# A change to a kernel

A Trainium2 kernel in raw Bass. Each change is traced through the code before it is run; then its result is given, and at the end why.

## The inputs

From the reference program:

~~~python
kernel_name = 'mk_gps_d2_gnn_r16_e6b60b'
~~~

The reference program's inputs, by name, type and shape:

~~~text
x: float32 [6250, 256]
src: int32 [100000]
dst: int32 [100000]
edge_attr_10: float32 [100000, 10]
edge_attr_4: float32 [100000, 4]
L0_gnn_W1: float32 [256, 1024]
L0_gnn_b1: float32 [1024]
L0_gnn_gamma: float32 [1024]
L0_gnn_beta: float32 [1024]
L0_gnn_W2: float32 [1024, 256]
L0_gnn_b2: float32 [256]
L0_mix_w_norm1: float32 [256]
L0_mix_w_qkv: float32 [256, 768]
L0_mix_w_out: float32 [256, 256]
L0_mix_b_out: float32 [256]
L0_mix_w_norm2: float32 [256]
L0_ffn_router_w1: float32 [256, 128]
L0_ffn_router_b1: float32 [128]
L0_ffn_router_w2: float32 [128, 6]
L0_ffn_router_b2: float32 [6]
L0_ffn_expert_w1: float32 [6, 256, 256]
L0_ffn_expert_b1: float32 [6, 256]
L0_ffn_expert_w2: float32 [6, 256, 256]
L0_ffn_expert_b2: float32 [6, 256]
L0_ffn_expert_w3: float32 [6, 256, 256]
L0_ffn_expert_b3: float32 [6, 256]
L1_gnn_w_00_0: float32 [64, 64]
L1_gnn_w_11_0: float32 [64, 64]
L1_gnn_w_01_1: float32 [64, 64]
L1_gnn_w_10_1: float32 [64, 64]
L1_gnn_fc_w1: float32 [10, 64]
L1_gnn_fc_w2: float32 [64, 1]
L1_mix_Wqkv: float32 [1536, 256]
L1_mix_Wout: float32 [256, 512]
L1_mix_bout: float32 [256]
L1_ffn_Wr: float32 [256, 8]
L1_ffn_br: float32 [8]
L1_ffn_W1: float32 [8, 256, 512]
L1_ffn_b1: float32 [8, 512]
L1_ffn_W2: float32 [8, 512, 256]
L1_ffn_b2: float32 [8, 256]
L1_ffn_gamma: float32 [256]
L1_ffn_beta: float32 [256]
~~~

## The kernel

This version passes the check below. Parts that the changes do not touch are left out, as marked.

~~~python
import math
from contextlib import ExitStack
import concourse.bass as bass
from concourse import mybir
F32 = mybir.dt.float32
I32 = mybir.dt.int32
U32 = mybir.dt.uint32
ALU = mybir.AluOpType
ACT = mybir.ActivationFunctionType
AX = mybir.AxisListType.X
ds = bass.ds
N, D, E = 6250, 256, 100000
P = 128
TN = 125
BN = 2 * TN
NB = N // BN
DC = D // P
WIN = 48
NPAD = N + WIN
CUT = 112
NTILE = -(-E // P)
NG = NTILE // 2
# ... lines 23 to 32 left out
MUL = 64
SPREAD = 4.0
SPAN = 2 * P * N / E * (1 + 4.5 / math.sqrt(2 * P))
JOB = 2 * P
# ... lines 37 to 42 left out
RB = 20
# ... lines 44 to 47 left out
        self.sem, self.names, self.at = sem, names, 0
    def done(self, ins, name):
        assert self.names[self.at % len(self.names)] == name, (self.names, self.at, name)
        self.at += 1
        ins.then_inc(self.sem, 1)
    def wait(self, eng, i, name):
        value = i * len(self.names) + self.names.index(name) + 1
        if not isinstance(value, int) or value > 0:
            eng.wait_ge(self.sem, value)
class Landing:
# ... lines 58 to 61 left out
    def start_rows(self, e, dst, src, u):
        for part in (slice(0, CUT), slice(CUT, TN)):
            e.dma_start(dst[part], src[part]).then_inc(self.sems[u], 16)
    def wait(self, eng, u, h):
        value = 16 * self.per * (h + 1)
        if not isinstance(value, int) or value > 0:
            eng.wait_ge(self.sems[u], value)
# ... lines 69 to 90 left out
def gps_kernel(nc, A, out):
# ... lines 92 to 98 left out
    class Phase:
# ... lines 100 to 109 left out
        def sem(self, name):
            self.sems.append(nc.alloc_semaphore(name=f"{self.name}_{name}"))
# ... lines 112 to 124 left out
    with top:
        ps = top.enter_context(nc.psum_tensor("ps", [P, 8, 512], F32))
# ... lines 127 to 167 left out
        s_held = {engine: sem(f"held_{engine}") for engine in ("DVE", "PE", "Pool")}
# ... lines 169 to 184 left out
        def timeline(n_steps, *plans):
            starts = [({s: i for i, s in enumerate(when)}, stages) for when, stages in plans]
            for s in range(n_steps):
                for at, stages in starts:
                    for fn, lag in stages:
                        if s - lag in at:
                            fn(at[s - lag])
# ... lines 192 to 199 left out
        NT, full = 2 * NB, 96
        MEETS = [(int(reach(k * P, -1)) // TN, min(int(reach(min(k * P + P, E) - 1, 1)), N - 1) // TN)
                 for k in range(NTILE)]
        OPENS = [min(k for k in range(NTILE) if MEETS[k][0] <= b <= MEETS[k][1]) for b in range(NT)]
        CLOSES = [max(k for k in range(NTILE) if MEETS[k][0] <= b <= MEETS[k][1]) for b in range(NT)]
        WINS = [min(WIN, 4 * math.ceil((2 * SPAN * min((2 * g + 2) * P / E, 1.0) + 3) / 4)) for g in range(NG)]
        with Phase("p0") as ph:
# ... lines 207 to 235 left out
            with nc.Block() as block:
# ... lines 237 to 304 left out
                def _(e):
# ... lines 306 to 356 left out
                    wide = base[:, :].unsqueeze(2).broadcast_to([P, NG, 2])
# ... lines 358 to 380 left out
        with Phase("p3f") as ph:
            rows = ph.sb("rows", [TN, NT, D])
            lft = ph.sb("lft", [P, NTILE])
            now = ph.sb("now", [P, 1], I32)
            got = ph.sb("got", [P, D])
# ... lines 386 to 388 left out
            s_rows, s_hot, s_sum, s_add = (ph.sem(n) for n in ("rows", "hot", "sum", "add"))
            s_idx, s_pe, s_dve, s_chain, s_own, s_end = (ph.sem(n) for n in ("idx", "go_pe", "go_dve", "chain", "own", "end"))
            with nc.Block() as block:
                @block.sync
                def _(e):
                    some = e.value_load(flag0[0:1, 0:1], min_val=0, max_val=E)
                    with e.If(some > 0):
                        e.wait_ge(s_tables, 3 * 16)
                        e.dma_start(lft[:, :], left_d).then_inc(s_own, 16)
                        e.dma_start(rows[:, :, :], xn_d[0:N, :].rearrange("(t p) f -> p t f", p=TN)).then_inc(s_own, 16)
# ... lines 399 to 423 left out
                            e.sem_inc(s_held["PE"], 1)
# ... lines 425 to 465 left out
        def copies(n):
            return max(1, P // n)
        def one_hot(e, to, offsets, w=WIN):
            return e.tensor_tensor(to, iota[:, 0:w].unsqueeze(1).broadcast_to([P, 2, w]),
                                   offsets.unsqueeze(2).broadcast_to([P, 2, w]), ALU.is_equal)
        FOLD = [b for b in range(RB, NT, RB)]
# ... lines 472 to 474 left out
        with Phase("g1") as ph:
            GB, HR, SR, LEAD, AR = 12, 7, 2, 10, 4
            got = ph.sb("got", [P, 2 * GB, D])
# ... lines 478 to 527 left out
            parts = ph.sb("parts", [P, 4, MUL])
# ... lines 529 to 536 left out
            s_w, s_w1, s_c, s_z, s_d, s_v, s_bn, s_ws, s_set, s_var, s_inv, s_parts, s_wz, s_wm = (
                ph.sem(n) for n in ("w", "w1", "c", "z", "d", "v", "bn", "ws", "set", "var", "inv", "parts", "wz", "wm"))
            landed = ph.landing("got", GB, 2)
            ready = ph.steps("ready", "hot")
            summed = ph.steps("summed", "sums")
            own_in = ph.landing("own", SR, 2)
            added = ph.steps("added", "add")
# ... lines 544 to 567 left out
            hsum = ph.steps("hsum", "xb", "h")
# ... lines 569 to 585 left out
            TILES = range(NTILE)
            GROUPS = every(1, 2, NG)
            QKV = every(0, 12, NB)
            MIX = [QKV[-1] + 23]
            ATT = every(MIX[0], 9, NT)
# ... lines 591 to 603 stand in the diff
                    e.dma_start(wqkv[:, :, :], chunked(A["L0_mix_w_qkv"])).then_inc(s_w, 16)
                    e.dma_start(wn1[:, :], A["L0_mix_w_norm1"].rearrange("(c p) -> p c", p=P),
                                allow_slow_non_contiguous=True).then_inc(s_w, 16)
                    consts = [(wout[:, :, :], chunked(A["L0_mix_w_out"])),
# ... lines 608 to 640 left out
                    def load_rest(i):
                        for k, name in enumerate(("00_0", "11_0", "01_1", "10_1")):
                            for half in (LO, HI):
                                e.dma_start(parts[half, k, :], A[f"L1_gnn_w_{name}"]).then_inc(s_parts, 16)
# ... lines 645 to 663 left out
                    timeline(LAST_STEP, ([u - 10 for u in UPS], [(load_own, 0)]), ([WTS[-1] + 8], [(load_edges, 0)]),
                             (QKV, [(load_xn, 0), (store_q, 20)]), (ATT, [(store_att, 27), (load_att, 0)]),
                             (UPS, [(store_h, 10)]), ([40], [(load_rest, 0)]))
# ... lines 667 to 672 left out
                def _(e):
                    e.memset(v1[:, :, :, P:P + HD0], 1.0).then_inc(s_one, 1)
                    e.memset(eps[:, :], 1e-6).then_inc(s_eps, 1)
                    def gather(k):
                        if k % 2 == 0:
                            summed.wait(e, k // 2 - GB, "sums")
# ... lines 679 to 699 left out
                def _(e):
# ... lines 701 to 705 left out
                    def acts_kv(t):
                        def stage(i):
# ... lines 708 to 712 left out
                            acts.done(e.activation(v1[:, t, :, 0:P], ps[0:TN, 6 + t, D:2 * D].rearrange("p (c n) -> p c n", c=DC),
                                                   ACT.Copy), f"v{t}")
                        return stage
                    def acts_q(i):
                        proj.wait(e, i, "q")
                        feat.wait(e, i - 1, "q")
                        bank = ps[:, 5, 0:2 * BN].rearrange("p (c n) -> p c n", c=DC)
                        acts.done(e.activation(eq[:, :, :], bank, ACT.Exp), "eq")
                        acts.done(e.activation(rq[:, :, :], bank, ACT.Relu), "rq")
# ... lines 722 to 739 left out
                    def zero(b):
                        formed.wait(e, (b - RB) // 2, "h")
                        pads = [ring[:, :, RING1:RING1 + WIN]] if b % RB == 0 else []
                        for part in (*pads, ring[:, :, cols(b)]):
                            ins = e.activation(part, iota[:, 0:1].unsqueeze(2).broadcast_to([P, DC, part.shape[2]]), ACT.Copy)
                        blank.done(ins, "zero")
                    def copy_up(q):
                        def stage(i):
# ... lines 748 to 750 left out
                            upcopy.done(e.activation(hid[:, i % 2, 2 * q:2 * q + 2, :],
                                                     ps[:, 5 + (4 * i + q) % 2, 0:2 * BN].rearrange("p (k n) -> p k n", k=2),
                                                     ACT.Copy), str(q))
                        return stage
                    def copy_emb(i):
                        eturn.wait(e, i, "turn")
                        hidden.wait(e, i - 2, "hid")
                        ecopy.done(e.activation(embT[:, i % 2, :], ps[0:UU * K1, 2, 0:P], ACT.Copy), "embT")
# ... lines 759 to 763 left out
                    timeline(LAST_STEP,
                             (ZERO, [(zero, 0)]), (EDGE, [(do_silu, 7), (copy_emb, 3)]),
                             (QKV, [(acts_q, 18), (acts_kv(1), 16), (acts_kv(0), 14), (copy_xr, 10)]),
                             (ATT, [(one_plus, 22), (root, 17), (square, 15)]),
                             (UPS, [(copy_up(3), 8), (copy_up(2), 7), (copy_up(1), 6), (copy_up(0), 5)]))
                @block.vector
                def _(e):
# ... lines 771 to 776 left out
                    def message_maps(i):
                        e.wait_ge(s_wz, 1)
                        e.wait_ge(s_parts, 8 * 16)
                        for slot, half, k, factor, m in MAPS:
                            to = wm[half, slot, 0:MUL] if m == 0 else wm[half, slot, MUL + m - 1:D:3]
                            e.tensor_scalar(to, parts[half, k, :], ALPHA * factor, None, ALU.mult).then_inc(s_wm, 1)
                    def make_hot(g):
                        w = WINS[g]
                        summed.wait(e, g - HR, "sums")
# ... lines 786 to 799 stand in the diff
                        up.wait(e, i - 2, "3")
                        added.wait(e, CLOSES[2 * i + 1] // 2, "add")
                        if 2 * i in FOLD:
                            to = ring[:, :, cols(2 * i)][:, :, 0:WIN]
                            folded.done(e.tensor_tensor(to, to, ring[:, :, RING1:RING1 + WIN], ALU.add), "pad")
                            folded.wait(e, FOLD.index(2 * i), "pad")
# ... lines 806 to 845 left out
                    def divide(i):
                        dens.wait(e, i, "den")
                        outs.wait(e, i - 1, "out")
                        bank = ps[:, 3, 0:2 * TN].rearrange("p (c n) -> p c n", c=DC)
                        zs.done(e.tensor_scalar(den[:, :, :], bank, 1e-6, None, ALU.add), "eps")
# ... lines 851 to 854 left out
                    def add_xb(i):
                        a_in.wait(e, i % AR, i // AR)
                        hsum.done(e.tensor_tensor(xa[:, i % AR, :], xa[:, i % AR, :], bout[:, :], ALU.add), "xb")
                    def add_h(i):
                        xp_out.wait(e, i % AR, i // AR - 1)
                        outs.wait(e, i, "out")
                        hsum.wait(e, i, "xb")
# ... lines 862 to 890 left out
                    def stats(q):
                        def stage(i):
                            upcopy.wait(e, i, str(q))
                            for c in (2 * q, 2 * q + 1):
                                ins = e.bn_stats(hst[:, c, i, :], hid[:, i % 2, c, :])
# ... lines 896 to 902 stand in the diff
                             (ATT, [(finish, 24), (invert, 19), (add_h, 13), (divide, 9), (add_xb, 8)]),
                             (UPS, [(stats(3), 10), (stats(2), 9), (stats(1), 8), (stats(0), 7)]),
                             (WTS, [(copy_weights, 3)]), (EDGE, [(radial, 9)]), ([EDGE[-1]], [(scale_chunk, 13)]))
                    stat.wait(e, NB - 1, "3")
# ... lines 907 to 922 left out
                @block.tensor
                def _(e):
                    def sums(g):
# ... lines 926 to 935 stand in the diff
                                              start=(j == 0), stop=(j == 1))
                        summed.done(mm, "sums")
                    def turn_x(i):
# ... lines 939 to 1090 left out
                e.sem_inc(s_held["DVE"], 1)
# ... lines 1092 to 1127 left out
        with Phase("p5") as ph:
# ... lines 1129 to 1139 left out
            before = ph.sb("before", [TN, TN])
# ... lines 1141 to 1163 left out
            done = ph.sb("done", [P, NJ, NE0])
# ... lines 1165 to 1177 left out
            sums1 = ph.steps("sums", "b2", "x1")
            ln = RowNorm(ph, "ln", ("f0", "f1"))
            turn = ph.steps("turn", "turn")
            copied = ph.steps("copied", "cols")
# ... lines 1182 to 1199 left out
            with nc.Block() as block:
                @block.sync
                def _(e):
# ... lines 1203 to 1209 left out
                    def load(i, u, h):
                        down.wait(e, i - 2, "rows")
# ... lines 1212 to 1217 left out
                    def pad_rows(at, b):
                        rows = jobs_d[ds(at, JOB), :].rearrange("(t p) f -> p t f", t=2)
                        e.dma_start(rows[:, :, 0:D], blank[:, :, :]).then_inc(s_pad, 16)
                        e.dma_start(rows[:, :, D:RW], pad[:, b, :, :]).then_inc(s_pad, 16)
# ... lines 1222 to 1255 left out
                def _(e):
                    e.wait_ge(s_w, 80)
                    e.wait_ge(s_w2, 16)
                    def rows(i, u, h):
# ... lines 1260 to 1267 left out
                    def turned(i, u, h):
                        ln.norm.wait(e, i, "f1")
                        copied.wait(e, i - 1, "cols")
# ... lines 1271 to 1276 left out
                    def router(i, u, h):
                        copied.wait(e, i, "cols")
# ... lines 1279 to 1338 left out
                def _(e):
# ... lines 1340 to 1342 left out
                    def wide(x, n):
# ... lines 1344 to 1353 left out
                    def x1_of(i, u, h):
                        down.wait(e, i, "rows")
# ... lines 1356 to 1452 left out
        with Phase("p6") as ph:
            WB, XB, YB, ZB = 3, 4, 4, 3
# ... lines 1455 to 1461 left out
            to = ph.sb("to", [P, YB, 2], I32)
# ... lines 1463 to 1474 left out
            copied = ph.steps("copied", "x")
            up = [ph.steps(n, "mm") for n in ("a", "b", "c")]
# ... lines 1477 to 1484 left out
            with nc.Block() as block:
                @block.sync
                def _(e):
                    def load(j, u, h):
                        turn.wait(e, j - XB, "x")
                        ids.wait(e, j - XB, "to")
# ... lines 1491 to 1537 left out
                def _(e):
                    def turn_x(j, u, h):
                        x_in.wait(e, j % XB, j // XB)
                        copied.wait(e, j - 1, "x")
# ... lines 1542 to 1546 left out
                    def layer(k, src):
                        def stage(j, u, h):
                            if k == 0:
                                weights.wait(e, j, "w")
                                copied.wait(e, j, "x")
                            else:
                                act[k - 1].wait(e, j, "c1")
                            act[k].wait(e, j - 2, "c1")
# ... lines 1555 to 1561 left out
                    def layer_c(j, u, h):
                        act[1].wait(e, j, "c1")
# ... lines 1564 to 1571 left out
                    def turned(i, u, h):
                        ln.norm.wait(e, i, "v1")
                        mcopied.wait(e, i - 2, "T")
                        if i == 0:
                            copied.wait(e, NJ - 1, "x")
# ... lines 1577 to 1596 left out
                def _(e):
# ... lines 1598 to 1603 left out
                    def address(j, u, h):
                        x_in.wait(e, j % XB, j // XB)
                        y_out.wait(e, j % YB, j // YB - 1)
                        ids.done(e.tensor_scalar(goes[:, j % YB, :], xr[:, j % XB, :, D + 1], job_rank[:, j:j + 1], float(N),
                                                 ALU.not_equal, ALU.mult), "goes")
                        ids.wait(e, j, "goes")
                        ids.done(e.tensor_tensor(to[:, j % YB, :], goes[:, j % YB, :], xr[:, j % XB, :, D], ALU.add), "to")
# ... lines 1611 to 1641 left out
        layer0.close()
        SL, WK, IC = 7, 4 * WIN, H1 * HD1 // P
        INNER = H1 * HD1
        def weighted(e, to, hot, weights, j, w=WIN):
# ... lines 1646 to 1653 stand in the diff
                to = ps[:, bank, at:at + r * n].rearrange("p (r n) -> p r n", r=r)
                at += r * n
                for j in range(2):
                    mm = e.matmul(to, rows[j][:, c * P:(c + 1) * P],
# ... lines 1658 to 1665 stand in the diff
            msg = ph.sb("msg", [P, SL, NW * WIN])
            left = ph.sb("left", [P, NG, 2])
            now = ph.sb("now", [P, 2], I32)
            got = ph.sb("got", [P, 2, D])
            hot = ph.sb("hot", [P, 2, WIN])
            wide = ph.sb("wide", [P, SL * TN])
            hotw = wide[:, 0:2 * WK].rearrange("p (j n) -> p j n", j=2)
            start = ph.sb("start", [P, 1])
            off = ph.sb("off", [P, 2])
            x2 = got[0:TN, 0, :]
            mt = wide[:, :].rearrange("p (k n) -> p k n", k=SL)
            w1b = ph.sb("w1b", [2 * K1, 2, C1])
            w2r = wide[:, 2 * WK + P:2 * WK + P + C1]
            emb = ph.sb("emb", [P, 2, K1])
            embT = wide[0:2 * K1, 2 * WK:2 * WK + P]
            hs = hotw[:, 0, 0:2 * C1].rearrange("p (j c) -> p j c", j=2)
            hwr = hotw[:, 1, 0:2 * C1].rearrange("p (j c) -> p j c", j=2)
            rad = ph.sb("rad", [P, 2])
            wr = ph.sb("wr", [P, 2, 4])
            s_l, s_rows, s_hot, s_sum, s_add = (ph.sem(n) for n in ("l", "rows", "hot", "sum", "add"))
# ... lines 1686 to 1688 left out
            with nc.Block() as block:
# ... lines 1690 to 1709 left out
                def _(e):
                    some = e.value_load(flag0[0:1, 0:1], min_val=0, max_val=E)
                    with e.If(some > 0):
                        e.memset(w1b[:, :, :], 0.0).then_inc(s_wz, 1)
                        e.wait_ge(s_pad, 32)
                        with e.Fori(0, NG) as g:
                            e.tensor_copy(now[:, :], idx[:, ds(g * 2, 2)]).then_inc(s_idx, 1)
                            e.wait_ge(s_idx, 1)
                            for j in range(2):
                                e.indirect_dma_start(got[:, j, :], None, xm_d, bass.IndirectOffsetOnAxis(
# ... lines 1720 to 1730 left out
                def _(e):
                    some = e.value_load(flag0[0:1, 0:1], min_val=0, max_val=E)
                    with e.If(some > 0):
                        with e.Fori(0, NG) as g:
                            e.wait_ge(s_eT, 1)
                            e.activation(embT[:, :], ps[0:2 * K1, 2, 0:P], ACT.Copy).then_inc(s_ec, 1)
# ... lines 1737 to 1742 left out
                def _(e):
                    some = e.value_load(flag0[0:1, 0:1], min_val=0, max_val=E)
                    with e.If(some > 0):
                        e.wait_ge(s_l, 16 * 4 + 1)
                        with e.Fori(0, NG) as g:
                            e.wait_ge(s_rows, g * 48 + 48)
                            e.sem_inc(s_held["PE"], 1)
# ... lines 1750 to 1754 left out
                            with e.Fori(0, NW) as w:
                                e.wait_ge(s_add, w + 1)
                                e.wait_ge(s_hot, w + 1)
                                edge_sums(e, 0, [got[:, j, :] for j in range(2)], hotw).then_inc(s_sum, 1)
# ... lines 1759 to 1767 left out
                def _(e):
                    some = e.value_load(flag0[0:1, 0:1], min_val=0, max_val=E)
                    wt = wts[:, 0:NTILE, :].rearrange("p (g j) k -> p g j k", j=2)
                    with e.If(some > 0):
                        e.memset(msg[:, :, :], 0.0).then_inc(s_l, 1)
                        e.wait_ge(s_l, 16 * 4 + 1)
                        with e.Fori(0, NG) as g:
# ... lines 1775 to 1784 left out
                            e.memset(start[:, :], -float(WIN)).then_inc(s_chain, 1)
                            with e.Fori(0, NW) as w:
                                e.wait_ge(s_chain, w * 3 + 1)
                                e.tensor_scalar(start[:, :], start[:, :], float(WIN), None, ALU.add).then_inc(s_chain, 1)
# ... lines 1789 to 1794 left out
                                weighted(e, hotw, hot, wr, 0)
                                weighted(e, hotw, hot, wr, 1).then_inc(s_hot, 1)
                                e.wait_ge(s_sum, w + 1)
                                to = msg[:, :, ds(w * WIN, WIN)]
                                e.tensor_tensor(to, to, sums_of(0),
# ... lines 1800 to 1802 left out
                        e.sem_inc(s_go, 1)
                        with e.Fori(0, NT) as i:
                            e.tensor_copy(mt[:, :, :], msg[:, :, ds(i * TN, TN)]).then_inc(s_mt, 1)
                            e.wait_ge(s_x2, i * 16 + 16)
# ... lines 1807 to 1813 stand in the diff
            hot = ph.sb("hot", [P, HR, 2, WIN])
            hotw = ph.sb("hotw", [P, HR, 2, WK])
            rel = ph.sb("rel", [P, NG, 2])
            base = ph.sb("base", [1, NG], I32)
# ... lines 1818 to 1844 left out
            xb = half[0:TN, 2 * XI * D:(2 * XI + XB) * D].rearrange("p (u f) -> p u f", u=XB)
            x3 = half[0:TN, (2 * XI + XB) * D:(2 * XI + XB + XR) * D].rearrange("p (u f) -> p u f", u=XR)
            f3 = ph.sb("f3", [TN, FR, D])
            f3T = ph.sb("f3T", [P, FR, DC, TN])
# ... lines 1849 to 1851 left out
            landed = ph.landing("got", GB, 2)
            ready = ph.steps("ready", "hot", "hotw")
            ready1 = ph.steps("ready1", "hotw")
# ... lines 1855 to 1862 left out
            summed = ph.steps("summed", "sums")
            added = ph.steps("added", "add")
# ... lines 1865 to 1876 left out
            f_out, t_out = (ph.landing(n, FR) for n in ("fo", "to"))
            rows = ph.steps("rows", "rows")
            biased = ph.steps("biased", "xb")
            sums3 = ph.steps("sums", "x3")
            ln = RowNorm(ph, "ln", ("f",), tiles=1, bufs=XR)
            turn = ph.steps("turn", "turn")
            copied = ph.steps("copied", "c0", "c1")
            GROUPS = every(FIRST, 1, NG)
            UNITS = [(n, v) for n in range(1, NCH) for v in range(NV)]
            RAD = [FIRST + 4 + P // 2 * (n - 1) + 13 * v // 4 for n, v in UNITS]
            CHUNKS = [RAD[NV * n + NV - 1] for n in range(NCH - 1)]
            for n in range(1, NCH):
                assert CHUNKS[n - 1] + 12 <= FIRST + P // 2 * n + 1
            KV = every(FIRST + 6, 4, NT)
# ... lines 1891 to 1905 stand in the diff
                @block.sync
                def _(e):
                    for to, src in ((rel[:, :, :].rearrange("p g j -> p (g j)"), rel_d), (base[:, :], base_d)):
                        e.dma_start(to, src).then_inc(s_in, 16)
# ... lines 1910 to 1927 left out
                    def load(i):
                        if i == 0:
                            dots.wait(e, NT - 1, "dots")
                        rows.wait(e, i - XI, "rows")
# ... lines 1932 to 1934 left out
                        biased.wait(e, i - XI, "xb")
                        x_in.start(e.dma_start(x2[:, i % XI, :], tile_of(x2_d, i)), i % XI)
                    def store_x3(i):
                        sums3.wait(e, i, "x3")
                        x_out.start(e.dma_start(tile_of(x3_d, i), x3[:, i % XR, :]), i % XR)
                    def store_f3(i):
                        ln.norm.wait(e, i, "f")
                        f_out.start(e.dma_start(tile_of(f3_d, i), f3[:, i % FR, :]), i % FR)
                    def store_f3T(i):
                        copied.wait(e, i, "c1")
                        t_out.start(e.dma_start(f3T_d[i], f3T[:, i % FR, :, :].rearrange("p c n -> p (c n)")), i % FR)
                    timeline(LAST_STEP, (CHUNKS[:-1], [(lambda i: load_emb(i + 2), 2)]), (KV, [(load_kv, 0)]), ([FIRST], [(load_rest, 0)]),
                             (P9, [(load, 0), (store_x3, 6)]), (F3, [(store_f3, 1), (store_f3T, 4)]))
                    for s, n in ((x_out, XR), (f_out, FR), (t_out, FR)):
# ... lines 1949 to 1953 left out
                def _(e):
                    e.memset(w1b[:, :, :], 0.0).then_inc(s_wz, 1)
                    def gather(g):
                        summed.wait(e, g - GB, "sums")
                        e.sem_inc(s_held["Pool"], 1)
                        for j in range(2):
                            landed.start(e.indirect_dma_start(
                                got[:, 2 * (g % GB) + j, :], None, xm_d,
                                bass.IndirectOffsetOnAxis(ap=idx[:, 2 * g + j:2 * g + j + 1], axis=0)), g % GB)
# ... lines 1963 to 1972 left out
                    timeline(LAST_STEP, (GROUPS, [(gather, 0)]), ([FIRST + 8], [(mask, 0)]), (PAIRS, [(roots, 15)]))
                @block.scalar
                def _(e):
                    def zero(b):
                        rows.wait(e, b - RB, "rows")
                        to = ring[:, :, cols(b)]
                        pads = [ring[:, :, RING1:RING1 + WIN]] if b % RB == 0 else []
                        for part in (*pads, to):
                            ins = e.activation(part, iota[:, 0:1].unsqueeze(2).broadcast_to([P, SL, part.shape[2]]), ACT.Copy)
                        blank.done(ins, "zero")
                    def square(i):
                        sizes.wait(e, i - 1, "sum")
                        dots.wait(e, i - 2, "dots")
                        for q, bank, name in ((0, KB[i % 2], "k"), (H1, V, "v")):
                            proj.wait(e, i, name)
                            squares.done(e.activation(sq[:, q:q + H1, :].rearrange("p h d -> p (h d)"), ps[0:TN, bank, :],
                                                      ACT.Square), name)
                        squares.done(e.activation(v1[:, i % 2, :], ps[0:TN, V, :], ACT.Copy), "copy")
                    def roots(i):
                        sizes.wait(e, i, "prod")
                        kn.wait(e, i - 2, "k")
                        kroot.done(e.activation(rs[:, i % 2, :], pr[:, i % 2, :], ACT.Sqrt), "root")
                    def copy(i):
# ... lines 1996 to 2002 stand in the diff
                        ready.wait(e, g, "hot")
                        scaled.wait(e, n - 1, "wr")
                        summed.wait(e, g - HR, "sums")
                        w = WINS[g]
                        for m in range(4):
                            ins = e.activation(hotw[:, u, 1, m * w:(m + 1) * w], hot[:, u, 1, 0:w], ACT.Copy,
                                               scale=chunk(n)[:, k, m:m + 1])
                        ready1.done(ins, "hotw")
                    def copy_emb(i):
                        eturn.wait(e, i, "turn")
                        hidden.wait(e, i - 2, "hid")
                        ecopy.done(e.activation(embT[:, i % 2, :], ps[0:UU * K1, 2, 0:P], ACT.Copy), "embT")
# ... lines 2015 to 2020 left out
                    timeline(LAST_STEP, (GROUPS, [(weigh, 3)]), (RAD, [(do_silu, 7), (copy_emb, 3)]), (ZERO, [(zero, 0)]),
                             (KV, [(square, 5), (roots, 8)]), (F3, [(copy, 2)]))
                @block.vector
                def _(e):
# ... lines 2025 to 2031 left out
                    def make_hot(g):
                        if g == 0:
                            e.wait_ge(s_in, 32)
                        summed.wait(e, g - HR, "sums")
                        u = g % HR
                        w = WINS[g]
# ... lines 2038 to 2041 left out
                        ready.done(weighted(e, hotw[:, u, :, :], hot[:, u, :, 0:w], chunk(n)[:, k:k + 2, :], 0, w), "hotw")
# ... lines 2043 to 2056 left out
                    def scale_weights(i):
                        n = i + 1
                        rturn.wait(e, i, "T")
                        ready1.wait(e, P // 2 * (n - 1) - 1, "hotw")
                        k = min(P, NTILE - n * P)
                        scaled.done(e.tensor_tensor(wr[:, n % 2, 0:k, :], wts[:, n * P:n * P + k, :],
# ... lines 2063 to 2076 stand in the diff
                        to = ring[:, :, at:at + WIN]
                        folded.done(e.tensor_tensor(to, to, ring[:, :, RING1:RING1 + WIN], ALU.add), "pad")
                    def size(i):
                        u = i % 2
# ... lines 2081 to 2108 left out
                    def add_bias(i):
# ... lines 2110 to 2112 left out
                        sums3.wait(e, i - XB, "x3")
                        biased.done(e.tensor_tensor(xb[:, i % XB, :], x2[:, i % XI, :], bout[:, :], ALU.add), "xb")
                    def x3_of(i):
                        r = i % XR
# ... lines 2117 to 2123 stand in the diff
                        ln.root.wait(e, i // 2, "root")
# ... lines 2125 to 2131 stand in the diff
                             (F3, [(f3_of, 0)]), (P9, [(x3_of, 5), (add_bias, 3)]))
                @block.tensor
                def _(e):
                    def sums(g):
# ... lines 2136 to 2144 stand in the diff
                            e.wait_ge(e_in, 16 * sum(len(chunk_rows(m)) for m in range(1, n + 1)))
                            scaled.wait(e, n - 2, "wr")
                        ecopy.wait(e, i - 1, "embT")
                        eturn.done(e.transpose(ps[0:UU * K1, 2, 0:P], emb[:, v * UU * K1:(v + 1) * UU * K1], ident[:, :]), "turn")
# ... lines 2149 to 2159 left out
                    def project(i):
# ... lines 2161 to 2163 left out
                        for bank, name, at in ((KB[i % 2], "k", 0), (V, "v", INNER)):
# ... lines 2165 to 2168 left out
                            for c in range(DC):
                                mm = e.matmul(ps[0:TN, bank, :], kT[:, i % 2, c, :], wkv[:, c, at:at + INNER],
# ... lines 2171 to 2192 left out
                                              start=(j == 0), stop=(j == IC - 1))
                        mm.then_inc(s_m, 1)
                    def product(i):
# ... lines 2196 to 2203 stand in the diff
                        if i in FOLD:
                            folded.wait(e, FOLD.index(i), "pad")
                        for k in range(SL):
                            mm = e.matmul(to, ring[:, k, cols(i)], wm[:, k, :], start=False, stop=(k == SL - 1))
# ... lines 2208 to 2216 stand in the diff
                             (KV, [(products, 11), (project, 3)]), (MIX, [(mix_wo, 1), (mix_wq, 3)]), (F3, [(turned, 1)]),
                             (P9, [(product, 4)]))
        with Phase("p11") as ph:
            FC = F1 // P
# ... lines 2221 to 2336 left out
            f3T = ph.sb("f3T", [P, 2, 2, DC * TN])
            hid = ph.sb("hid", [P, 2, 2, FC, BN])
            f3 = ph.sb("f3", [TN, 2, 2, D])
            x3 = ph.sb("x3", [TN, 2, 2, D])
# ... lines 2341 to 2343 left out
            BANKS = [f"{q}" for q in range(FC)]
# ... lines 2345 to 2347 left out
            sums = ph.steps("sums", "bias", "z")
            ln = RowNorm(ph, "ln", ("n0", "n1"))
            fin = ph.steps("fin", "beta", "gamma", "out")
            with nc.Block() as block:
                @block.sync
                def _(e):
                    def load_columns(i, u, h):
                        up.wait(e, i - 2, BANKS[-1])
                        c_in.start(e.dma_start(f3T[:, u, :, :], f3T_d[ds(i * 2, 2), :, :].rearrange("t p n -> p t n")), u)
                    def load_rows(i, u, h):
                        sums.wait(e, i - 2, "bias")
# ... lines 2359 to 2368 left out
                def _(e):
                    def layer_up(i, u, h):
                        c_in.wait(e, u, h)
                        for q in range(FC):
                            act.wait(e, i - 1, BANKS[q])
# ... lines 2374 to 2380 left out
                    def layer_down(i, u, h):
                        sums.wait(e, i - 2, "z")
                        act.wait(e, i, BANKS[-1])
# ... lines 2384 to 2391 left out
                def _(e):
                    def gelu(i, u, h):
                        down.wait(e, i - 2, "rows")
                        for q in range(FC):
                            up.wait(e, i, BANKS[q])
# ... lines 2397 to 2406 left out
                def _(e):
                    def both(x):
                        return x[:, :].unsqueeze(1).broadcast_to([TN, 2, D])
                    def residual(i, u, h):
# ... lines 2411 to 2413 left out
                        down.wait(e, i, "rows")
                        sums.wait(e, i, "bias")
                        sums.done(e.tensor_tensor(z[:, u, :, :], ps[0:TN, 4 + u, :].rearrange("p (t f) -> p t f", t=2),
                                                  z[:, u, :, :], ALU.add), "z")
                        sums.wait(e, i, "z")
# ... lines 2419 to 2455 left out
~~~

## The check

Each version is built for the chip and then run in the instruction-level simulator with its race detector on. The run must end, and the outputs must be finite and agree with the reference within bounds. A version can fail by a data race, a semaphore race, a deadlock, NaN or inf, wrong values, a read of memory that it has not written, or a refusal by the build. The simulator fills memory that was never written with NaN and refuses most reads of bytes that still belong to an earlier tile.

## Change 1, to the kernel above

~~~diff
--- before.py
+++ after.py
@@ -591,13 +591,16 @@
             WTS = every(90, 20, ST)
             UPS = []
             for i in range(NB):
-                UPS.append(max(GROUPS[CLOSES[2 * i + 1] // 2] + LEAD + 2, QKV[-1] + 20 if i == 0 else UPS[-1] + 8))
+                UPS.append(max(GROUPS[CLOSES[2 * i + 1] // 2] + LEAD + 5, QKV[-1] + 20 if i == 0 else UPS[-1] + 8))
             ZERO = [b if b < RB else UPS[(b - RB) // 2] + 3 + b % 2 for b in range(NT)]
             for b in range(RB, NT):
                 assert ZERO[b] < GROUPS[OPENS[b - 1] // 2] + LEAD, b
             EDGE = every(QKV[-1] + 40, 4, NV)
-            LAST_STEP = max(NTILE + LEAD + 6, UPS[-1] + 16, ATT[-1] + 36, WTS[-1] + 8)
+            LAST_STEP = max(NTILE + LEAD + 8, UPS[-1] + 16, ATT[-1] + 36, WTS[-1] + 8)
             ORDER = (1, 0, 2, 3)
+            ADDS = [GROUPS[g] + LEAD + 5 - g % 2 for g in range(NG)]
+            def sums_at(g):
+                return ps[:, g // 2 % 2, g % 2 * D:(g % 2 + 1) * D]
             with nc.Block() as block:
                 @block.sync
                 def _(e):
@@ -786,14 +789,14 @@
                         ready.done(one_hot(e, hot[:, g % HR, :, 0:w], rel[:, g, :], w), "hot")
                     def accumulate(g):
                         at = e.value_load(base_i[0:1, g:g + 1], min_val=0, max_val=RING1 - 1)
-                        summed.wait(e, g, "sums")
+                        summed.wait(e, min(g | 1, NG - 1), "sums")
                         added.wait(e, g - 1, "add")
                         reach = min(REACH[g] + 1, NT - 1)
                         if g == 0 or reach > min(REACH[g - 1] + 1, NT - 1):
                             blank.wait(e, reach, "zero")
                         w = WINS[g]
                         to, n = ring[:, :, ds(at, w)], copies(w) * w
-                        added.done(e.tensor_tensor(to, to, ps[:, g % 2, 0:DC * n].rearrange("p (c n) -> p c n", c=DC)[:, :, 0:w],
+                        added.done(e.tensor_tensor(to, to, sums_at(g)[:, 0:DC * n].rearrange("p (c n) -> p c n", c=DC)[:, :, 0:w],
                                                    ALU.add), "add")
                     def form_h(i):
                         hturn.wait(e, i, "T")
@@ -896,7 +899,7 @@
                             stat.done(ins, str(q))
                         return stage
                     timeline(LAST_STEP,
-                             (GROUPS, [(accumulate, LEAD + 2)]), (UPS, [(form_h, 1)]), (GROUPS, [(make_hot, 1)]),
+                             (ADDS, [(accumulate, 0)]), (UPS, [(form_h, 1)]), (GROUPS, [(make_hot, 1)]),
                              ([4], [(scale_weights, 0)]), ([60], [(message_maps, 0)]),
                              (QKV, [(acc_kv, 21), (feat_q, 19), (feat_k, 17), (scale_x, 8)]),
                              (MIX, [(mix_copy, 3), (mix_turned, 1), (mix_parts, 0)]),
@@ -926,10 +929,10 @@
                         w = WINS[g]
                         landed.wait(e, g % GB, g // GB)
                         ready.wait(e, g, "hot")
-                        added.wait(e, g - 2, "add")
+                        added.wait(e, (g | 1) - 4, "add")
                         r = copies(w)
                         for c in range(DC):
-                            to = ps[:, g % 2, c * r * w:(c + 1) * r * w].rearrange("p (r w) -> p r w", r=r)
+                            to = sums_at(g)[:, c * r * w:(c + 1) * r * w].rearrange("p (r w) -> p r w", r=r)
                             for j in range(2):
                                 mm = e.matmul(to, got[:, 2 * (g % GB) + j, c * P:(c + 1) * P],
                                               hot[:, g % HR, j, 0:w].unsqueeze(1).broadcast_to([P, r, w]),
@@ -1646,8 +1649,7 @@
             return e.tensor_tensor(to[:, j, 0:4 * w].rearrange("p (k w) -> p k w", k=4),
                                    hot[:, j, :].unsqueeze(1).broadcast_to([P, 4, w]),
                                    weights[:, j, :].unsqueeze(2).broadcast_to([P, 4, w]), ALU.mult)
-        def edge_sums(e, bank, rows, hotw, w=WIN):
-            at = 0
+        def edge_sums(e, bank, rows, hotw, w=WIN, at=0):
             for c in range(DC):
                 n = 4 * w if c == 0 else 3 * w
                 r = copies(n)
@@ -1658,8 +1660,8 @@
                                   hotw[:, j, c * w:4 * w].unsqueeze(1).broadcast_to([P, r, n]),
                                   start=(j == 0), stop=(j == 1))
             return mm
-        def sums_of(bank, w=WIN):
-            at = (copies(4 * w) - 1) * 4 * w
+        def sums_of(bank, w=WIN, at=0):
+            at = at + (copies(4 * w) - 1) * 4 * w
             return ps[:, bank, at:at + SL * w].rearrange("p (k n) -> p k n", k=SL)
         with Phase("p8f") as ph:
             NW = (N + WIN - 1) // WIN
@@ -1807,7 +1809,7 @@
                             e.wait_ge(s_mm, i + 1)
                             e.tensor_tensor(x2, x2, ps[0:TN, 1, 0:D], ALU.add).then_inc(s_y, 1)
         with Phase("g2") as ph:
-            GB, HR, BANKS, LEAD, FIRST = 13, 7, (0, 1), 5, 0
+            GB, HR, LEAD, FIRST = 13, 7, 5, 0
             XI, XB, XR, FR = 5, 4, 8, 4
             ring = ph.sb("ring", [P, SL, RING1 + WIN])
             got = ph.sb("got", [P, 2 * GB, D])
@@ -1891,15 +1893,25 @@
             MIX = [KV[-1] + 13]
             P9 = []
             for b in range(NT):
-                P9.append(max(FIRST + CLOSES[b] // 2 + LEAD, P9[-1] + 3 if b else MIX[0] + 3))
+                P9.append(max(FIRST + CLOSES[b] // 2 + LEAD + 1, P9[-1] + 3 if b else MIX[0] + 3))
             ZERO = [b if b < RB else P9[b - RB] + 5 for b in range(NT)]
             for b in range(RB, NT):
-                assert ZERO[b] < FIRST + OPENS[b - 1] // 2 + LEAD + 1, b
+                assert ZERO[b] < FIRST + OPENS[b - 1] // 2 + LEAD + 2, b
             assert sorted(ZERO) == ZERO
             PAIRS = [P9[b] for b in range(1, NT, 2)]
-            F3 = [P9[b | 1] + 14 + b % 2 for b in range(NT)]
-            LAST_STEP = P9[-1] + 24
+            F3 = [P9[b | 1] + 14 + 3 * (b % 2) for b in range(NT)]
+            LAST_STEP = P9[-1] + 26
             KB, V, DOTS = (3, 4), 5, 6
+            ROWS, TURN, FREE = 3, 5, (0, 1, 4, 6)
+            ALONE = -(-(MIX[0] + 10 - FIRST) // 4) * 4
+            assert WINS[ALONE - 1] <= 36
+            ADDS = [GROUPS[g] + LEAD + (2 if g >= ALONE else 3 - g % 2) for g in range(NG)]
+            def last_of(g):
+                return g if g >= ALONE else g | 1
+            def bank_of(g):
+                return (FREE[g % 4], 0) if g >= ALONE else (g // 2 % 2, g % 2 * D)
+            BEFORE = [max((last_of(k) for k in range(g) if bank_of(k)[0] == bank_of(g)[0] and last_of(k) < g), default=-1)
+                      for g in range(NG)]
             def chunk(n):
                 return wr[:, n % 2, :, :] if n else wr0
             with nc.Block() as block:
@@ -1996,7 +2008,7 @@
                         turn.wait(e, i, "turn")
                         t_out.wait(e, i % FR, i // FR - 1)
                         for c in range(DC):
-                            copied.done(e.activation(f3T[:, i % FR, c, :], ps[:, 5 + i % 2, c * TN:(c + 1) * TN], ACT.Copy,
+                            copied.done(e.activation(f3T[:, i % FR, c, :], ps[:, TURN, c * TN:(c + 1) * TN], ACT.Copy,
                                                      accum_out=fsum[:, c, i:i + 1]), f"c{c}")
                     def weigh(g):
                         u, n, k = g % HR, g // (P // 2), 2 * g % P + 1
@@ -2063,14 +2075,14 @@
                                                     ps[:, 2, 0:k].unsqueeze(2).broadcast_to([P, k, 4]), ALU.mult), "wr")
                     def accumulate(g):
                         at = e.value_load(base[0:1, g:g + 1], min_val=0, max_val=RING1 - 1)
-                        summed.wait(e, g, "sums")
+                        summed.wait(e, last_of(g), "sums")
                         added.wait(e, g - 1, "add")
                         reach = min(REACH[g] + 1, NT - 1)
                         if g == 0 or reach > min(REACH[g - 1] + 1, NT - 1):
                             blank.wait(e, reach, "zero")
                         w = WINS[g]
                         to = ring[:, :, ds(at, w)]
-                        added.done(e.tensor_tensor(to, to, sums_of(BANKS[g % len(BANKS)], w), ALU.add), "add")
+                        added.done(e.tensor_tensor(to, to, sums_of(bank_of(g)[0], w, bank_of(g)[1]), ALU.add), "add")
                     def fold(i):
                         added.wait(e, CLOSES[FOLD[i]] // 2, "add")
                         at = (FOLD[i] % RB) * TN
@@ -2117,7 +2129,7 @@
                         rows.wait(e, i, "rows")
                         biased.wait(e, i, "xb")
                         x_out.wait(e, r, i // XR - 1)
-                        sums3.done(e.tensor_tensor(x3[:, r, :], ps[0:TN, 3 + i % 2, 0:D], xb[:, i % XB, :], ALU.add), "x3")
+                        sums3.done(e.tensor_tensor(x3[:, r, :], ps[0:TN, ROWS, 0:D], xb[:, i % XB, :], ALU.add), "x3")
                         sums3.wait(e, i, "x3")
                         ln.row_stats(e, i, r, x3[:, r:r + 1, :])
                     def f3_of(i):
@@ -2125,7 +2137,7 @@
                         turn.wait(e, i - FR, "turn")
                         f_out.wait(e, i % FR, i // FR - 1)
                         ln.norm.done(ln.scaled(e, i % XR, 0, f3[:, i % FR, :], x3[:, i % XR, :]), "f")
-                    timeline(LAST_STEP, (GROUPS, [(accumulate, LEAD + 1)]), ([P9[b] for b in FOLD], [(fold, 3)]),
+                    timeline(LAST_STEP, (ADDS[0::2], [(lambda i: accumulate(2 * i), 0)]), (ADDS[1::2], [(lambda i: accumulate(2 * i + 1), 0)]), ([P9[b] for b in FOLD], [(fold, 3)]),
                              (RAD, [(radial, 9)]), (CHUNKS, [(scale_weights, 12)]), (GROUPS, [(make_hot, 1)]), ([FIRST], [(centre, 1)]),
                              (KV, [(scale_k, 9), (size, 6)]),
                              (MIX, [(mix_masked, 0), (mix_inner, 2), (mix_outer, 4)]),
@@ -2136,9 +2148,9 @@
                         landed.wait(e, g % GB, g // GB)
                         ready.wait(e, g, "hotw")
                         ready1.wait(e, g, "hotw")
-                        added.wait(e, g - len(BANKS), "add")
-                        summed.done(edge_sums(e, BANKS[g % len(BANKS)], [got[:, 2 * (g % GB) + j, :] for j in range(2)],
-                                              hotw[:, g % HR, :, :], WINS[g]), "sums")
+                        added.wait(e, BEFORE[g], "add")
+                        summed.done(edge_sums(e, bank_of(g)[0], [got[:, 2 * (g % GB) + j, :] for j in range(2)],
+                                              hotw[:, g % HR, :, :], WINS[g], bank_of(g)[1]), "sums")
                     def turn_emb(i):
                         n, v = UNITS[i]
                         if v == 0:
@@ -2196,8 +2208,8 @@
                         if i == 0:
                             e.wait_ge(s_f, 3)
                         x_in.wait(e, i % XI, i // XI)
-                        sums3.wait(e, i - 2, "x3")
-                        to = ps[0:TN, 3 + i % 2, 0:D]
+                        sums3.wait(e, i - 1, "x3")
+                        to = ps[0:TN, ROWS, 0:D]
                         for c in range(DC):
                             e.matmul(to, xmT[:, i % XI, c, :], mix1[:, c, :], start=(c == 0), stop=False)
                         added.wait(e, CLOSES[i] // 2, "add")
@@ -2208,9 +2220,9 @@
                         rows.done(mm, "rows")
                     def turned(i):
                         ln.norm.wait(e, i, "f")
-                        copied.wait(e, i - 2, "c1")
+                        copied.wait(e, i - 1, "c1")
                         for c in range(DC):
-                            mm = e.transpose(ps[:, 5 + i % 2, c * TN:(c + 1) * TN], f3[:, i % FR, c * P:(c + 1) * P],
+                            mm = e.transpose(ps[:, TURN, c * TN:(c + 1) * TN], f3[:, i % FR, c * P:(c + 1) * P],
                                              ident[0:TN, 0:TN])
                         turn.done(mm, "turn")
                     timeline(LAST_STEP, (GROUPS, [(sums, LEAD)]), (RAD, [(hidden_of, 5), (turn_emb, 1)]), (CHUNKS, [(turn_radial, 11)]),
~~~

### Trace

**Step 1. Hunks.**
- g1 schedule: UPS +3, LAST_STEP +2; new ADDS and `sums_at` (banks 0/1, 256-column halves).
- g1 `accumulate`: waits for the pair's sums, reads `sums_at(g)`, runs from ADDS.
- g1 `sums`: waits `(g | 1) - 4`, writes `sums_at(g)`.
- `edge_sums`, `sums_of`: new offset `at`.
- g2: BANKS removed; P9 +1, ZERO assert +1, F3 odd +2, LAST_STEP +2; ROWS, TURN, FREE, ALONE, ADDS, `last_of`, `bank_of`, BEFORE added.
- g2 `copy`, `x3_of`, `product`, `turned`: one bank each (3 or 5) instead of two.
- g2 `accumulate`, `sums`, timeline: new banks, waits and two plans.

**Step 2. g1 widths.** NTILE = 782, NG = 391. `copies(w) * w` is at most 128, so DC = 2 blocks use at most 256 columns, the size of a half. At w = 44, r = 2 and 176 columns are used. The halves do not overlap.

**Step 3. g1 ordering.** Could PE write a bank while DVE reads it? Groups 0 and 1 share bank 0, and `accumulate(0)` waits for sums 1. `sums(4)` and `sums(5)` both wait for add 1, since (4|1)-4 = 1. Groups 2 and 3 form a wait value of 0, which is skipped, and they use fresh bank 1. The last group, 390, waits on min(391, 390) = 390. Every DVE read therefore follows both writes of its bank, and the next write follows both reads.

**Step 4. Start flags.** `sums(1)` starts with `start=(j == 0)` in the bank where group 0 lies finished. The Trainium skill's PSUM page says this clears bits and not data, and matmuls complete in program order. Each (c, j) chain ends before the next starts, so no partial sum is still open when bits are cleared. The values stay.

**Step 5. g1 timeline.** Taking GROUPS[g] = 1 + 2g, ADDS runs 16, 17, 20, 21, ..., last 781 + 15 = 796, while LAST_STEP is at least 800. The steps are distinct and increasing, as `added.done` needs. `sums(4)` is at step 19 and add 1 at 17; in general the awaited odd add is at 2g+9 and an even g's sums at 2g+11. No circular wait arises. `form_h` runs at group +16, after its add at +15 or +14.

**Step 6. Does the g1 ZERO assert still hold with UPS 3 later?** The definition of `reach` is left out. WINS grows linearly with the edge index, which suggests node n is near N(e/E)². On that reading block 19 opens near group 238, giving about 487, against ZERO[20] = 308 + 3 = 311. For b = 49 UPS[14] is near 626 and the bound near 771. Three steps fit in that room, though the exact tables are unseen.

**Step 7. g2 constants.** KV ends at 6 + 196 = 202, MIX = 215, ALONE = ceil(225/4)·4 = 228. WINS[227]: 41·0.584 + 3 = 26.9, so 28; the assert of 36 holds. Paired groups need 4w + 3w = 196 columns at w = 28, and small w with copies stays at or under 128 per c. Both fit in 256. `sums_of` skips the first copies from the same `at`, so its 7w columns are the last copy of c = 0 and the first of c = 1.

**Step 8. g2 pairs and the handover.** BEFORE[4] = BEFORE[5] = 1; BEFORE[3] = -1. At the switch, group 228 takes bank 0 and waits add 225; 229 takes bank 1 and waits add 227; 230 and 231 take banks 4 and 6 without a wait; 232 waits 228. ADDS: groups 0 and 1 are both at step 8, which would collide in one dictionary, hence the two plans, even listed before odd. Groups 226 and 227 are at 234, 228 at 235. Order is kept. `sums(229)` is at PE step 234 and its add 227 at DVE step 234; that add needs only sums 227 from step 232, so no cycle.

**Step 9. Banks 4 and 6 without a wait.** They were KB[1] and DOTS; are their readers finished before `sums(230)` at step 235? PE has first issued `product(0)` at P9[0] + 4 = 222, behind `e.wait_ge(s_f, 3)`, and that product consumes `mix1`. The mix chain starts from the dots, which start from the scaled keys, whose scaling follows `square` through `kroot`. So the last KB and DOTS readers appear to lie behind that wait. The s_f increments and mix banks are left out. The old `product(1)` and `turned(1)` already took banks 4 and 6 around these steps, so the later RAD work must use other banks.

**Step 10. Single banks 3 and 5.** `product(i)` waits `sums3.wait(e, i - 1, "x3")`, which `x3_of(i - 1)` signals after its read; it is at P9[i-1]+5, and P9 spacing is 3, so it precedes P9[i]+4. `turned(i)` waits `copied` i-1 "c1", after both copies. F3 offsets 14 and 17, with the next pair at 20 or later, keep the copy at F3+2 ahead of the next turn at F3+4. Both close.

**Step 11. Rings.** x3 has 8 slots: `f3_of(i)` is at most 17 after P9, while the slot is rewritten at 24 + 5. The store of f3T is at P9 + 21 and LAST_STEP at P9 + 26. `product` at P9+4 is at least CLOSES//2 + 10, while the add is at most at +8.

**Step 12. g2 ZERO.** ZERO[20] = 218 + 5 = 223 against about 245; ZERO[49] is near 316 against about 390. The ordering chain product, zero, accumulate is consistent in steps.

**Step 13. Weighing.** Names resolve in the printed lines, and operands stay PSUM plus SBUF on DVE. `edge_sums(e, 0, ...)` in p8f keeps its defaults. No fault was found. The riskiest access is the first sums write into banks 4 and 6, closed by `e.wait_ge(s_f, 3)` on the same queue. The forecast is a pass, with the residue in unseen bank users and `reach`.

Verdict before the run: it passes the check (chance of passing: 84 in 100).

### Result

The version passed the check. It also gave the right result on a Trainium2 chip.

## Why change 1 passed

A near version failed with a data race:

~~~text
PsumBankConflict: PSUM bank conflict (core 0): DVE READ(ps) and the earlier PE WRITE(ps) both use PSUM bank 0, partitions 0-31, and nothing orders them: the earlier instruction is PE instruction #36 and engine DVE is only synchronized with PE instructions through #26.
Prior Instruction I-15357 :  PE Matmult out=[dt.float32@ps_set+256:[[4096, 128], [1, 128]]] in=[dt.float32@g1_hot_set+240:[[672, 128], [0, 32], [1, 4]], dt.float32@g1_got_set+1280:[[6144, 128], [1, 128]]] start_tensor_calc=False stop_tensor_calc=True tile_size=(128, 128) tile_position=(0, 0) 
[cut]
~~~

From that version to this one (the hunks that bear on the fault; 9 others are left out):

~~~diff
--- before.py
+++ after.py
@@ -599,7 +599,7 @@
             LAST_STEP = max(NTILE + LEAD + 8, UPS[-1] + 16, ATT[-1] + 36, WTS[-1] + 8)
             ORDER = (1, 0, 2, 3)
+            ADDS = [GROUPS[g] + LEAD + 5 - g % 2 for g in range(NG)]
             def sums_at(g):
-                at = g // 2 % 2 * D
-                return ps[:, g % 2, at:at + D]
+                return ps[:, g // 2 % 2, g % 2 * D:(g % 2 + 1) * D]
             with nc.Block() as block:
                 @block.sync
@@ -790,5 +790,5 @@
                     def accumulate(g):
                         at = e.value_load(base_i[0:1, g:g + 1], min_val=0, max_val=RING1 - 1)
-                        summed.wait(e, g, "sums")
+                        summed.wait(e, min(g | 1, NG - 1), "sums")
                         added.wait(e, g - 1, "add")
                         reach = min(REACH[g] + 1, NT - 1)
@@ -900,5 +900,5 @@
                         return stage
                     timeline(LAST_STEP,
-                             (GROUPS, [(accumulate, LEAD + 5)]), (UPS, [(form_h, 1)]), (GROUPS, [(make_hot, 1)]),
+                             (ADDS, [(accumulate, 0)]), (UPS, [(form_h, 1)]), (GROUPS, [(make_hot, 1)]),
                              ([4], [(scale_weights, 0)]), ([60], [(message_maps, 0)]),
                              (QKV, [(acc_kv, 21), (feat_q, 19), (feat_k, 17), (scale_x, 8)]),
@@ -930,5 +930,5 @@
                         landed.wait(e, g % GB, g // GB)
                         ready.wait(e, g, "hot")
-                        added.wait(e, g - 4, "add")
+                        added.wait(e, (g | 1) - 4, "add")
                         r = copies(w)
                         for c in range(DC):
~~~

The easiest break was one PSUM bank holding two groups in different column halves. The deciding rule is on the PSUM skill page, and the message enforces it: two engines in one bank and quadrant collide even at disjoint columns, so ordering must be by bank.

The near version put group g in bank `g % 2`, half `g // 2 % 2`. To guard the bank, its `sums` waited only for `added.wait(e, g - 4, "add")`, its `accumulate` only for sums g. The message's PE write is group 2: output `ps_set+256`, `g1_hot_set+240` = 2·96+48 and `g1_got_set+1280` = 5·256, so slot 2, j = 1. The wait value for g = 2 is -1, so no wait is issued. The DVE read is likely `accumulate(0)` on bank 0, ordered only after sums 0.

The passing version puts a pair in one bank, `ps[:, g // 2 % 2, g % 2 * D:(g % 2 + 1) * D]`. `summed.wait(e, min(g | 1, NG - 1), "sums")` holds each read until both writes end, and `added.wait(e, (g | 1) - 4, "add")` holds each write until both earlier reads of that bank end. ADDS places the reads after the pair's second sums and before the next sums in that bank, so these waits form no circle. Here sums 4 and 5 both wait for add 1.

The trace in hindsight. The forecast was right. Step 3 decided it, by running the pair waits for groups 0 to 5 and 390.

Step 10 is false in "P9 spacing is 3": the code's `max` makes it at least 3. Step 11 is false in "at most 17 after P9": for even i it is P9[i+1]+14, more than 17 where spacing exceeds 3. Step 12's own 316 gives P9[29] = 311, above 218+87 = 305, so it does exceed 3. Neither verdict changes: a wider spacing only moves `product(i)` later, and the x3 slot is rewritten at P9[i+8]+5, which is at least P9[i+1]+26 and so after P9[i+1]+14.

Step 6 and step 12 rested on the left-out `reach`, and step 9 on left-out s_f and mix lines. The pass settles these for the checker; the chip's right result agrees.

To carry over. When two matmul groups are packed into one PSUM bank and quadrant, check that each read is ordered after every earlier write there and each new write after every earlier read, whatever columns they use.
